# A change to a kernel

A Trainium2 kernel in raw Bass. Each change is traced through the code before it is run; then its result is given, and at the end why.

## The inputs

From the reference program:

~~~python
kernel_name = 'mk_gnn_resnorm_d4_gnn_r32_0ce99b'
~~~

The reference program's inputs, by name, type and shape:

~~~text
x: float32 [3125, 128]
src: int32 [50000]
dst: int32 [50000]
edge_attr_128: float32 [50000, 128]
edge_attr_4: float32 [50000, 4]
edge_attr_8: float32 [50000, 8]
edge_type_32: int32 [50000]
node_type_16: int32 [3125]
L0_gnn_Wk: float32 [2, 16, 128, 128]
L0_gnn_Wq: float32 [2, 16, 128, 128]
L0_gnn_Wv: float32 [2, 16, 128, 128]
L0_gnn_Wa: float32 [2, 16, 128, 128]
L0_gnn_Watt: float32 [2, 8, 32, 16, 16]
L0_gnn_Wmsg: float32 [2, 8, 32, 16, 16]
L0_gnn_pri: float32 [2, 8, 32]
L0_gnn_skip: float32 [2, 16]
L0_gnn_ln_g: float32 [2, 128]
L0_gnn_ln_b: float32 [2, 128]
L0_gnn_ff_w: float32 [128, 128]
L0_gnn_ff_b: float32 [128]
L1_gnn_We: float32 [128, 128]
L1_gnn_be: float32 [128]
L1_gnn_W1: float32 [256, 128]
L1_gnn_b1: float32 [128]
L1_gnn_W2: float32 [128, 128]
L1_gnn_b2: float32 [128]
L2_gnn_W_up_s: float32 [32, 32]
L2_gnn_W_up_v: float32 [32, 32]
L2_gnn_A1: float32 [8, 64]
L2_gnn_b1: float32 [64]
L2_gnn_A2: float32 [64, 64]
L2_gnn_b2: float32 [64]
L2_gnn_A3: float32 [64, 128]
L2_gnn_W_out_s: float32 [64, 32]
L2_gnn_W_out_v: float32 [64, 32]
L3_gnn_W1: float32 [128, 128]
L3_gnn_b1: float32 [128]
L3_gnn_g1: float32 [128]
L3_gnn_bt1: float32 [128]
L3_gnn_W2: float32 [128, 128]
L3_gnn_b2: float32 [128]
L3_gnn_g2: float32 [128]
L3_gnn_bt2: float32 [128]
~~~

## The kernel

This version passes the check below. Parts that the changes do not touch are left out, as marked.

~~~python
from contextlib import ExitStack
import concourse.bass as bass
import concourse.mybir as mybir
F32, I32, BF16, F16, U8, F32R = (
    mybir.dt.float32, mybir.dt.int32, mybir.dt.bfloat16, mybir.dt.float16, mybir.dt.uint8, mybir.dt.float32r)
ALU = mybir.AluOpType
ACT = mybir.ActivationFunctionType
AX = mybir.AxisListType
P = 128
N, E = 3125, 50000
NT = -(-N // P)
NP = NT * P
W = 512
J = W // P
G = 98
EP = G * W
# ... lines 17 to 19 left out
STREAMS, BLOCK, SEEK = 56, 8, 8
# ... lines 21 to 27 left out
NTYPES, RELS, HEADS, HS, LAYERS = 16, 32, 8, 16, 2
SLOTS = 40
# ... lines 30 to 35 left out
ROW = P + 4
WINDOWS = 32
# ... lines 38 to 45 left out
    def sb(self, name, shape, dt=F32):
        return self.stack.enter_context(self.nc.sbuf_tensor(f"{self.tag}_{name}", shape, dt))
    def ps(self, name, shape=(P, W)):
        return self.stack.enter_context(self.nc.psum_tensor(f"{self.tag}_{name}", list(shape), F32))
    def sem(self, name):
        s = self.nc.alloc_semaphore(f"{self.tag}_{name}")
        self.sems.append(s)
        return s
# ... lines 54 to 88 left out
def constants(nc, K):
    with Stage(nc, "cst") as s:
# ... lines 91 to 93 left out
        head, tile, part = s.sb("head", [P, P], I32), s.sb("tile", [P, HS], I32), s.sb("part", [P, 1], I32)
# ... lines 95 to 139 left out
def prepare(nc, K, D, hx, w):
    C = EP // P
    with Stage(nc, "idx") as s:
        searchable, typed, loaded, tiles_in, fetched, wiper, formed, opened, made = (
# ... lines 144 to 146 left out
        fine_in, turned, kept, moved, stored = (s.sem(x) for x in ("fine_in", "turned", "kept", "moved", "stored"))
        many_set, upon_set, past_set, types_set, marked_rows = (
            s.sem(x) for x in ("many_set", "upon_set", "past_set", "types_set", "marked_rows"))
        based, placed_rows, kinded, alphaed, gated, numbered, blank, sent, filled, rows_in = (
# ... lines 151 to 175 left out
        many = s.sb("many", [G, J])
# ... lines 177 to 192 left out
        bank, shift, place, base, kind, alpha = (s.ps(x) for x in ("bank", "shift", "place", "base", "kind", "alpha"))
        S = search_space(s)
# ... lines 195 to 198 left out
        def _(sp):
            sp.wait_ge(wiper, 1)
            for i in range(2):
                part = slice(i * SLOTS // 2, (i + 1) * SLOTS // 2)
# ... lines 203 to 440 left out
def load_chunks(nc, K, D, sp):
    short, whole = (G - (CHUNKS - 1) * CHUNK) * J * HEADS, (CHUNKS - 1) * CHUNK * W
    for h in range(HEADS):
        sp.dma_start(K.chunk_bias[h:P:HEADS, 0:(CHUNKS - 1) * P].rearrange("p (c i) -> p c i", i=P),
                     D.start_bias[0:whole].rearrange("(c t i) -> t c i", t=CHUNK * J, i=P)).then_inc(K.chunked, 16)
        sp.dma_start(K.chunk_bias[h:short:HEADS, (CHUNKS - 1) * P:CHUNKS * P],
                     D.start_bias[whole:EP].rearrange("(t i) -> t i", i=P)).then_inc(K.chunked, 16)
def search_space(s):
    S = Names()
    S.sought, S.weighed, S.counted, S.placed = (s.sem(x) for x in ("s_sought", "s_weighed", "s_counted", "s_placed"))
    S.seek = [s.ps(f"seek{u}") for u in range(2)]
    S.equal = [s.sb(f"equal{u}", [P, P]) for u in range(2)]
    S.found, S.again, S.away = (s.sb(x, [P, SEEK]) for x in ("found", "again", "away"))
# ... lines 454 to 463 left out
def search(nc, K, dve, S, i, turn):
# ... lines 465 to 476 left out
    part = slice(turn * SEEK, (turn + 1) * SEEK)
    dve.wait_ge(S.weighed, (i + 1) * SEEK)
    nc.vector.tensor_scalar(K.count[:, part], S.found[:, :], 256.0, None, ALU.min).then_inc(S.counted, 1)
# ... lines 480 to 482 left out
    nc.vector.tensor_tensor(S.away[:, :], K.spare[:, turn * SEEK % STREAMS:turn * SEEK % STREAMS + SEEK], K.cell[:, part], ALU.subtract).then_inc(S.counted, 1)
# ... lines 484 to 486 left out
    nc.vector.tensor_tensor(S.away[:, :], S.away[:, :], K.cell[:, part], ALU.add).then_inc(S.counted, 1)
    dve.wait_ge(S.counted, 5 * i + 5)
    nc.vector.tensor_copy(K.place[:, part], S.away[:, :]).then_inc(S.placed, 1)
# ... lines 490 to 498 left out
def project(nc, K, D, l, hx, w, wk, wv, rows, outs, seeks, turns):
    M = 3 * P
    n, tiles, RO = SLOTS // J, -(-NT // J), 4
    with Stage(nc, f"qkv{l}") as s:
        turned, copied, mapped, evac = (s.sem(x) for x in ("turned", "copied", "mapped", "evac"))
        stored = [s.sem(f"stored{u}") for u in range(RO)]
        fetched = [s.sem(f"fetched{k}") for k in range(tiles)]
# ... lines 506 to 513 left out
        S = search_space(s)
        rows_d = D.qkv.rearrange("(k j p) d -> k p j d", p=P, j=J)
        block = s.block()
        def many(k):
# ... lines 518 to 532 left out
        def _(pool):
# ... lines 534 to 538 left out
            for u in range(RO):
                pool.wait_ge(stored[u], 16 * len(range(u, n, RO)))
            for t in range(NT):
                nc.gpsimd.indirect_dma_start(rows[:, t, :], None, D.qkv,
                                             bass.IndirectOffsetOnAxis(ap=K.slot[:, t:t + 1], axis=0)).then_inc(fetched[t // J], 16)
            await_tiles(pool, turns, added)
        @block.tensor
        def _(pe):
            def flip_in(k):
                if k >= 2:
                    pe.wait_ge(copied, k - 1)
# ... lines 550 to 555 left out
            for k in range(n):
                pe.wait_ge(copied, k + 1)
                kinds = tile_kinds(nc, K, k)
                for j in range(J):
                    if k >= 1:
                        pe.wait_ge(evac, J * (k - 1) + j + 1)
                    nc.tensor.matmul(acc[j][:, 0:M], turn[k % 2][:, j * P:(j + 1) * P],
                                     w[:, bass.ds(kinds[j], 1), :].rearrange("p t o -> p (t o)"), start=True, stop=True).then_inc(mapped, 1)
# ... lines 564 to 569 left out
            for k in range(tiles):
                pe.wait_ge(fetched[k], 16 * many(k))
# ... lines 572 to 580 left out
        def _(act):
            def turn_out(k):
# ... lines 583 to 585 left out
                nc.scalar.activation(turn[k % 2][:, :], flip[k % 2][:, :], ACT.Copy).then_inc(copied, 1)
            turn_out(0)
            for k in range(n):
                if k + 1 < n:
                    turn_out(k + 1)
                if k >= RO:
                    act.wait_ge(stored[k % RO], 16 * (k // RO))
                for j in range(J):
                    act.wait_ge(mapped, J * k + j + 1)
                    nc.scalar.activation(out[k % RO][:, j, :], acc[j][:, 0:M], ACT.Copy).then_inc(evac, 1)
                act.wait_ge(evac, J * (k + 1))
                act.dma_start(rows_d[k], out[k % RO][:, :, :]).then_inc(stored[k % RO], 16)
            if l == 0:
                load_relations(act)
            for k in range(tiles):
                size = many(k) * P
# ... lines 602 to 606 left out
        def _(dve):
            for i in range(len(seeks)):
                search(nc, K, dve, S, i, seeks[i])
            dve.wait_ge(w_put, 16 * 3 * HEADS)
            nc.vector.scalar_tensor_tensor(wk[:, :, :], wk[:, :, :], float(HS) ** -0.5,
                                           pri[:, :].unsqueeze(2).broadcast_to([P, RELS, QUAD]), ALU.mult, ALU.mult).then_inc(w_scaled, 1)
def update(nc, K, D, l, hx, store, next_w, turns):
# ... lines 614 to 619 stand in the diff
            s.sem(x) for x in ("loaded", "inverted", "held", "scaled", "turned", "copied", "mapped", "lit"))
        less, mixed, counted, summed, rooted, over, shifted, normed, graded, stored = (
# ... lines 622 to 628 stand in the diff
        lift = [s.sb(f"lift{u}", [P, J, P]) for u in range(2)]
        mix = s.sb("mix", [P, SLOTS, P])
        stat = [s.sb(f"stat{u}", [P, J, 6]) for u in range(2)]
        mv = s.sb("mv", [P, SLOTS, 2])
        sd, rs, nm = (s.sb(x, [P, SLOTS]) for x in ("sd", "rs", "nm"))
# ... lines 634 to 636 left out
        STACK, R, FEATS = P // 16, 2, 4
        pairs = range(0, 3 * STACK) if l == 0 else range(3 * STACK, G // 2)
        zeroed, net_in, hid1, lit1, hid2, lit2 = (s.sem(x) for x in ("zeroed", "net_in", "hid1", "lit1", "hid2", "lit2"))
        feat_in = s.sem("feat_in")
        turned_in = [s.sem(f"turned_in{k}") for k in range(BLOCKS)]
        hid_out = [s.sem(f"hid_out{v}") for v in range(4)]
# ... lines 643 to 647 left out
        h2 = [s.sb(f"h2{v}", [P, W]) for v in range(4)]
        ph1 = [s.ps(f"ph1{v}") for v in range(R)]
        ph2 = [s.ps(f"ph2{v}") for v in range(R)]
# ... lines 651 to 656 stand in the diff
        def half(r):
            return slice(r * HALF * J, (r + 1) * HALF * J)
        def radial_pairs(k):
            return range(k * many // n, (k + 1) * many // n)
        @block.sync
        def _(sp):
# ... lines 663 to 668 left out
            for i in range(2):
# ... lines 670 to 672 left out
                sp.dma_start(a2[h, h], D.L2_gnn_A2).then_inc(net_in, 16)
                sp.dma_start(bb[h, 0:1], D.L2_gnn_b1.rearrange("(p o) -> p o", o=1)).then_inc(net_in, 16)
# ... lines 675 to 688 stand in the diff
        @block.gpsimd
        def _(pool):
# ... lines 691 to 698 stand in the diff
        @block.tensor
        def _(pe):
            def first_layer(i):
                v = pairs.start + i
# ... lines 703 to 706 left out
            def second_layer(i):
                pe.wait_ge(lit1, i + 1)
                if i >= R:
                    pe.wait_ge(lit2, i - R + 1)
                nc.tensor.matmul(ph2[i % R][:, :], a2[:, :], h1[i % R][:, :], start=True, stop=True).then_inc(hid2, 1)
            def flip_in(k):
                pe.wait_ge(scaled, k + 1)
                if k >= 2:
                    pe.wait_ge(copied, k - 1)
                for j in range(J):
                    last = nc.tensor.transpose(flip[k % 2][:, j * P:(j + 1) * P], agg[k % 2][:, j, :], K.ident[:, :])
                last.then_inc(turned, 1)
            flip_in(0)
            for k in range(n):
# ... lines 721 to 725 left out
                pe.wait_ge(copied, k + 1)
                if k >= 2:
                    pe.wait_ge(lit, k - 1)
                for j in range(J):
                    last = nc.tensor.matmul(acc[k % 2][:, j * P:(j + 1) * P], turn[k % 2][:, j * P:(j + 1) * P],
                                            w[:, bass.ds(kinds[j], 1), :].rearrange("p t o -> p (t o)"), start=True, stop=True)
# ... lines 732 to 741 left out
        def _(act):
# ... lines 743 to 747 left out
            def second_layer(i):
                act.wait_ge(hid2, i + 1)
                if i >= 4:
                    act.wait_ge(hid_out[i % 4], 16 * (i // 4))
                nc.scalar.activation(h2[i % 4][:, :], ph2[i % R][:, :], ACT.Silu, bias=bb[:, 1:2]).then_inc(lit2, 1)
            def turn_out(k):
# ... lines 754 to 756 left out
                nc.scalar.activation(turn[k % 2][:, :], flip[k % 2][:, :], ACT.Copy).then_inc(copied, 1)
# ... lines 758 to 794 left out
        def _(dve):
            nc.vector.memset(a1[:, :, :], 0.0).then_inc(zeroed, 1)
            nc.vector.memset(a2[:, :], 0.0).then_inc(zeroed, 1)
            def scale(k):
                u = k % 2
                dve.wait_ge(fetched[k], 16 * J)
                if k >= 2:
                    dve.wait_ge(scaled, k - 1)
                nc.vector.reciprocal(inv[u][:, :, :], got[k % 4][:, :, P:V]).then_inc(inverted, 1)
# ... lines 804 to 806 left out
                nc.vector.tensor_tensor(inv[u][:, :, :], inv[u][:, :, :],
                                        hx[:, part(k), P + 1:P + 2].broadcast_to([P, J, HEADS]), ALU.mult).then_inc(held, 1)
                dve.wait_ge(held, k + 1)
                nc.vector.tensor_tensor(agg[u][:, :, :].rearrange("p j (h c) -> p j h c", c=HS),
                                        got[k % 4][:, :, 0:P].rearrange("p j (h c) -> p j h c", c=HS),
                                        inv[u][:, :, :].unsqueeze(3).broadcast_to([P, J, HEADS, HS]), ALU.mult).then_inc(scaled, 1)
            def blend(k):
# ... lines 814 to 817 left out
                nc.vector.tensor_tensor(lift[u][:, :, :], lift[u][:, :, :], hx[:, part(k), 0:P], ALU.subtract).then_inc(less, 1)
# ... lines 819 to 840 left out
            def grade(k):
# ... lines 842 to 848 left out
                nc.vector.tensor_tensor(hx[:, part(k), 0:P], norm[u][:, :, :], shift[:, :].unsqueeze(1).broadcast_to([P, J, P]),
# ... lines 850 to 862 left out
            for k in range(HALF - 1, n):
                grade(k)
# ... lines 865 to 871 stand in the diff
            s.sem(x) for x in ("h_turned", "h_copied", "mapped", "added", "counted", "summed", "rooted", "over", "normed"))
        held, e_turned, e_copied, x_turned, x_copied, joined, kept = (
            s.sem(x) for x in ("held", "e_turned", "e_copied", "x_turned", "x_copied", "joined", "kept"))
        ff, we, we_turned, w_top, w_low, w_edge = (s.sb(x, [P, P]) for x in ("ff", "we", "we_turned", "w_top", "w_low", "w_edge"))
# ... lines 876 to 882 stand in the diff
        mv = [s.sb(f"mv{u}", [P, J, 2]) for u in range(2)]
        sd, rs, nm = ([s.sb(f"{x}{u}", [P, J]) for u in range(2)] for x in ("sd", "rs", "nm"))
        fold, h_flip, e_flip, x_flip = (s.ps(x) for x in ("fold", "h_flip", "e_flip", "x_flip"))
        acc, res = ([s.ps(f"{x}{u}") for u in range(2)] for x in ("acc", "res"))
        block = s.block()
        def tiles(k):
            return slice(k * J, min(NT, k * J + J))
        def many(k):
            return tiles(k).stop - tiles(k).start
        @block.sync
        def _(sp):
# ... lines 894 to 900 left out
            for i in range(MARKS):
                sp.dma_start(K.same[:, i * (EP // MARKS):(i + 1) * (EP // MARKS)],
                             D.same[i * (EP // MARKS):(i + 1) * (EP // MARKS)].partition_broadcast(P)).then_inc(marked, 16)
            sp.wait_ge(marked, 16 * MARKS)
        @block.gpsimd
# ... lines 906 to 925 stand in the diff
                    pe.wait_ge(added, k - 1)
# ... lines 927 to 933 left out
                for j in range(m):
                    last = nc.tensor.transpose(e_flip[:, j * P:(j + 1) * P], scaled[u][:, j, :], K.ident[:, :])
                last.then_inc(e_turned, 1)
            def join(k):
                u, m = k % 2, many(k)
# ... lines 939 to 941 left out
                for j in range(m):
                    last = nc.tensor.transpose(x_flip[:, j * P:(j + 1) * P], x[:, k * J + j, :], K.ident[:, :])
# ... lines 944 to 956 left out
            nc.tensor.transpose(fold[:, 0:P], we[:, :], K.ident[:, :]).then_inc(flipped, 1)
# ... lines 958 to 967 left out
        def _(act):
# ... lines 969 to 978 left out
            for k in range(n):
# ... lines 980 to 983 left out
                nc.scalar.activation(h_turn[u][:, 0:m * P], h_flip[:, 0:m * P], ACT.Copy).then_inc(h_copied, 1)
# ... lines 985 to 1002 left out
        def _(dve):
            def keep(k):
                m = many(k)
# ... lines 1006 to 1015 left out
            dve.wait_ge(refolded, 2)
# ... lines 1017 to 1026 stand in the diff
                    dve.wait_ge(normed, k - 1)
                nc.vector.tensor_tensor(total[u][:, 0:m, :], acc[u][:, 0:m * P].rearrange("p (t d) -> p t d", d=P),
# ... lines 1029 to 1051 left out
def next_rows(nc, K, D, tag, x, cols=None, weight=None, through=None, rows=None, scale=None, dram=None, final=None):
    with Stage(nc, tag) as s:
# ... lines 1054 to 1057 left out
        x_turned, x_copied, joined, kept, stored = (s.sem(x) for x in ("x_turned", "x_copied", "joined", "kept", "stored"))
# ... lines 1059 to 1061 left out
        got = s.sb("got", [P, NT, P]) if cols is None else None
        put = s.sb("put", [P, NT, P]) if dram is not None else rows
        x_turn = [s.sb(f"x_turn{u}", [P, W]) for u in range(2)]
        scaled, total = ([s.sb(f"{x}{u}", [P, J, P]) for u in range(2)] for x in ("scaled", "total"))
# ... lines 1066 to 1074 left out
        def tiles(k):
            return slice(k * J, min(NT, k * J + J))
        def many(k):
            return tiles(k).stop - tiles(k).start
        @block.sync
        def _(sp):
# ... lines 1081 to 1088 left out
            if dram is not None:
                view = dram.rearrange("(t p) d -> p t d", p=P)
                for k in range(n):
                    sp.wait_ge(kept, k + 1)
                    sp.dma_start(view[:, tiles(k), :], put[:, tiles(k), :]).then_inc(stored, 16)
                sp.wait_ge(stored, 16 * n)
            if final is not None:
                full = N // P
                view = final[0:full * P, :].rearrange("(t p) d -> p t d", p=P)
                for k in range(n):
                    sp.wait_ge(normed, k + 1)
                    if k < n - 1:
                        sp.dma_start(view[:, tiles(k), :], x[:, tiles(k), :]).then_inc(stored, 16)
                    else:
                        sp.dma_start(final[full * P:N, :], x[0:N - full * P, full, :]).then_inc(stored, 16)
                sp.wait_ge(stored, 16 * n)
        if cols is None:
            @block.gpsimd
            def _(pool):
                for t in range(NT):
                    nc.gpsimd.indirect_dma_start(got[:, t, :], None, D.sums,
                                                 bass.IndirectOffsetOnAxis(ap=K.end[:, t:t + 1], axis=0)).then_inc(sums_in[t // J], 16)
# ... lines 1111 to 1222 left out
def adjacency(nc, K, D, tag, rows, out, spare, low_part, relu_bias=None, prepare=None, residual=None, residual_bias=None):
    R = 4
    with Stage(nc, tag) as s:
        cells_in = [s.sem(f"cells_in{r}") for r in range(R)]
        used, ended, taken, tipped, copied, summed, numbered, hot, loaded, done, padded = (
# ... lines 1228 to 1250 left out
        def part(c):
            return slice(c * W, min(N, c * W + W))
        def tiles(k):
            return slice(k * J, min(NT, k * J + J))
# ... lines 1255 to 1303 left out
        def _(pe):
# ... lines 1305 to 1311 left out
            for i in range(NT):
# ... lines 1313 to 1318 left out
                for own in (high, low):
                    for c in range(n):
                        if i == NT - 1 and own is low and c == 0:
                            pe.wait_ge(taken, 1)
                            nc.tensor.transpose(ext[0:STREAMS, P:2 * P], ends[:, :], K.ident[:, :]).then_inc(tipped, 1)
                        last = add(i, c, own)
                last.then_inc(used, 1)
            pe.wait_ge(copied, 1)
# ... lines 1327 to 1332 left out
        def _(dve):
# ... lines 1334 to 1367 left out
            nc.vector.tensor_tensor(span_low[:, :], ext[0:STREAMS, P:2 * P], span_high[:, :].bitcast(F32), ALU.subtract).then_inc(copied, 1)
# ... lines 1369 to 1393 left out
        nc.gpsimd.indirect_dma_start(D.matrix, bass.IndirectOffsetOnAxis(ap=K.place[:, col:col + 1], axis=0),
                                     K.count[:, col:col + 1], None, compute_op=ALU.add).then_inc(added[b % BLOCKS], 16)
# ... lines 1396 to 1398 left out
def relation_table(nc, K, D, tag, wk, wv, key, value, query, turns, mark_chunks):
    Q = 4
    with Stage(nc, tag) as s:
        product, evac_low, evac_high = (s.sem(x) for x in ("product", "evac_low", "evac_high"))
        node_in, scattered = s.sem("node_in"), s.sem("scattered")
        stored = [s.sem(f"stored{q}") for q in range(Q)]
        kv = [s.sb(f"kv{u}", [P, 2, P]) for u in range(2)]
        part = [s.sb(f"part{q}", [P, RELS // Q, 2 * P]) for q in range(Q)]
        bank = [s.ps(f"bank{i}") for i in range(8)]
# ... lines 1408 to 1424 left out
        def _(sp):
            def tile(t):
                for q in range(Q):
                    sp.wait_ge(evac_low, t * 8 + 2 * q + 2)
                    sp.wait_ge(evac_high, t * 8 + 2 * q + 2)
                    sp.dma_start(table[bass.ds(t, 1), :, q * 8:q * 8 + 8, :].rearrange("t p r d -> (t p) r d"),
                                 part[q][:, :, :]).then_inc(stored[q], 16)
            for t in range(NT):
                tile(t)
            for q in range(Q):
                sp.wait_ge(stored[q], 16 * NT)
        def tiles(eng, tile):
            tile(0, 0)
            tile(1, 1)
            with eng.Fori(1, NT // 2) as q:
                tile(2 * q, 0)
                tile(2 * q + 1, 1)
            if NT % 2:
                tile(NT - 1, 0)
        @block.vector
        def _(dve):
            def tile(t, u):
                for c in range(8):
                    dve.wait_ge(product, t * 16 + c // 2 * 4 + c % 2 + 1)
                    if not (isinstance(t, int) and t == 0):
                        dve.wait_ge(stored[c // 2], t * 16)
# ... lines 1451 to 1453 left out
            if mark_chunks:
                dve.wait_ge(K.chunked, 32 * HEADS)
# ... lines 1456 to 1458 left out
        def _(act):
            def load(t, u):
                if not (isinstance(t, int) and t < 2):
                    act.wait_ge(product, (t - 1) * 16)
                nc.scalar.activation(kv[u][:, 0, :], key[:, bass.ds(t * P, P)], ACT.Copy).then_inc(node_in, 1)
                nc.scalar.activation(kv[u][:, 1, :], value[:, bass.ds(t * P, P)], ACT.Copy).then_inc(node_in, 1)
            def tile(t, u):
                for c in range(8):
# ... lines 1467 to 1469 left out
                    if not (isinstance(t, int) and t == 0):
                        act.wait_ge(stored[c // 2], t * 16)
# ... lines 1472 to 1491 left out
def attention(nc, K, D, tag, l, spare, turns):
    V = P + HEADS
    WIDE = V + P
    RR, RS, RQ, RM, RO, RE, LAG = 12, 11, 8, 5, 3, 2, 6
# ... lines 1496 to 1502 stand in the diff
        ranked = [s.sem(f"ranked{k}") for k in range(RQ)]
        tails_in = [s.sem(f"tails_in{i}") for i in range(2)]
        alike, expanded, multiplied, reduced, turned, rising, topped, centred, exped = (
            s.sem(x) for x in ("alike", "expanded", "multiplied", "reduced", "turned", "rising", "topped", "centred", "exped"))
        back, tallied, picked, spread, weighed, shared, summed, copied, kept = (
            s.sem(x) for x in ("back", "tallied", "picked", "spread", "weighed", "shared", "summed", "copied", "kept"))
# ... lines 1509 to 1511 left out
        joined, lifted, flipped, fixed, sent, held = (s.sem(x) for x in ("joined", "lifted", "flipped", "fixed", "sent", "held"))
# ... lines 1513 to 1521 left out
        logit = [s.sb(f"logit{u}", [P, CHUNK * J * HEADS]) for u in range(2)]
# ... lines 1523 to 1529 left out
        message = [s.sb(f"message{u}", [P, J, WIDE]) for u in range(RM)]
        out = [s.sb(f"out{k}", [P, J, WIDE]) for k in range(RO)]
        edge_stat = s.sb("edge_stat", [P, 4, TILES])
        edge_sum = [s.sb(f"edge_sum{i}", [P, 2, TILES]) for i in range(l + 1)]
        fix = message[0][0:G, :, :]
# ... lines 1535 to 1537 left out
        desk = s.ps("desk")
        own_ranks = [desk[:, u * J * CHUNK:(u + 1) * J * CHUNK].rearrange("p (j k) -> p j k", j=J) for u in range(2)]
# ... lines 1540 to 1547 stand in the diff
        joins, run_edge, more = hall[11][:, 0:TILES], hall[12], hall[13][:, 0:TILES]
        closing = [edge_sum[0][:, 0, :], edge_stat[:, 2, :]] + [x[:, 0, :] for x in edge_sum[1:]]
        tails = [rows[8 + i][0:G, :, :].rearrange("p j (f d) -> p j f d", f=2) for i in range(l + 1)]
        block = s.block()
        def width(c):
            return min(G - c * CHUNK, CHUNK) * J * HEADS
# ... lines 1554 to 1562 stand in the diff
        def _(sp):
            sp.dma_start(queries[:, 0:NT, :], D.query_rows.rearrange("(t p) d -> p t d", p=P)).then_inc(queries_in, 16)
            for g in range(G + LAG + 4):
# ... lines 1566 to 1572 left out
                if h >= 0 and wide(h):
                    if h >= RM:
                        sp.wait_ge(summed, J * (h - RM + 1))
# ... lines 1576 to 1582 stand in the diff
                    sp.dma_start(tails[i][:, j, :, :], ends_d[i][j]).then_inc(tails_in[i], 16)
        @block.gpsimd
        def _(pool):
            for g in range(G):
                if g >= RR:
                    pool.wait_ge(shared, g - RR + 1)
                for j in range(J):
                    t = g * J + j
# ... lines 1591 to 1609 stand in the diff
            def expand(g):
                window = tile_windows(nc, K, g)
# ... lines 1612 to 1615 left out
                for j in range(J):
                    nc.tensor.matmul(pq[g % 2][:, j * P:(j + 1) * P], near[g % RE][:, j, :],
                                     queries[:, bass.ds(window[j], 1), :].rearrange("p t d -> p (t d)"), start=True, stop=False)
                    last = nc.tensor.matmul(pq[g % 2][:, j * P:(j + 1) * P], far[g % RE][:, j, :],
                                            queries[:, 1:WINDOWS + 1, :][:, bass.ds(window[j], 1), :].rearrange("p t d -> p (t d)"), start=False, stop=True)
                last.then_inc(expanded, 1)
            def turn(c):
# ... lines 1623 to 1625 left out
                nc.tensor.transpose(pt[c % 2][0:width(c), 0:P], logit[c % 2][:, 0:width(c)], K.ident[:, :]).then_inc(turned, 1)
            def turn_back(c):
                pe.wait_ge(exped, c + 1)
                n = width(c)
                nc.tensor.transpose(pt[c % 2][:, P:P + n], weight[c % 2][0:n, :], K.ident[0:n, 0:n]).then_inc(back, 1)
# ... lines 1631 to 1636 left out
            def add_up(h):
                pe.wait_ge(shared, h + 1)
                pe.wait_ge(weighed, h + 1)
                if wide(h):
                    pe.wait_ge(edge_in[h % RM], 16 * len([x for x in range(h % RM, h + 1, RM) if wide(x)]))
                if h >= 2:
                    pe.wait_ge(copied, copies(h - 1))
                for j in range(J):
                    if wide(h):
                        nc.tensor.matmul(po[2][:, j * P:(j + 1) * P], mate[h % RS][:, j, :], message[h % RM][:, j, V:WIDE],
                                         start=True, stop=True)
                    if h >= 1:
                        pe.wait_ge(copied, copies(h - 1) + j // 2 + 1)
                    nc.tensor.matmul(po[j // 2][:, j % 2 * V:(j % 2 + 1) * V], mate[h % RS][:, j, :], message[h % RM][:, j, 0:V],
# ... lines 1651 to 1666 left out
            for i in range(l + 1):
                pe.wait_ge(tails_in[i], 16 * J)
                for f in range(2):
                    if i:
                        pe.wait_ge(gathered, f + 1)
                    for j in range(J):
                        last = nc.tensor.transpose(pq[f][:, j * G:(j + 1) * G], tails[i][:, j, f, :], K.ident[0:G, 0:G])
                    last.then_inc(tipped, 1)
            pe.wait_ge(joined, 14)
            pe.wait_ge(copied, copies(G))
            for i in range(2 + l):
                if i == 2:
                    pe.wait_ge(added_up, 5)
                for j in range(J):
                    last = nc.tensor.transpose(po[i][0:G, j * P:(j + 1) * P], closing[i][:, j:TILES:J], K.ident[:, :])
                last.then_inc(flipped, 1)
        @block.scalar
        def _(act):
# ... lines 1685 to 1708 left out
            def weigh(h):
# ... lines 1710 to 1713 left out
                at = h % CHUNK * J * HEADS
                nc.scalar.activation(message[h % RM][:, :, P:V], by_edge[c % 2][:, at:at + J * HEADS].rearrange("p (j n) -> p j n", n=HEADS),
                                     ACT.Copy).then_inc(weighed, 1)
            def put_out(h):
# ... lines 1718 to 1724 stand in the diff
                                         ACT.Copy).then_inc(copied, 1)
# ... lines 1726 to 1734 stand in the diff
                nc.scalar.activation(edge_stat[:, :, c * HS:c * HS + n],
                                     pt[c % 2][:, 2 * P:2 * P + 4 * HS].rearrange("p (q t) -> p q t", q=4)[:, :, 0:n], ACT.Copy).then_inc(kept, 1)
# ... lines 1737 to 1766 left out
            nc.scalar.activation(fix[:, :, 0:P], po[0][0:G, :].rearrange("p (j d) -> p j d", j=J), ACT.Copy).then_inc(fixed, 1)
            act.wait_ge(flipped, 2)
            nc.scalar.activation(fix[:, :, P:V], po[1][0:G, 0:W:HS].rearrange("p (j n) -> p j n", j=J), ACT.Copy).then_inc(fixed, 1)
            if l:
                act.wait_ge(flipped, 3)
                nc.scalar.activation(fix[:, :, V:WIDE], po[2][0:G, :].rearrange("p (j d) -> p j d", j=J), ACT.Copy).then_inc(fixed, 1)
        @block.vector
        def _(dve):
# ... lines 1775 to 1790 left out
            def score(g):
                dve.wait_ge(rows_in[g % RR], 16 * J * (g // RR + 1))
# ... lines 1793 to 1912 left out
def graph_layers(nc, K, D, tag, x, first, sums, normal, low_part, diagonal):
    R = 4
    with Stage(nc, tag) as s:
        cells_in = [s.sem(f"cells_in{r}") for r in range(R)]
        used, ended, taken, tipped, copied, summed, evened, counted, pooled, rooted, coined = (
            s.sem(x) for x in ("used", "ended", "taken", "tipped", "copied", "summed", "evened", "counted", "pooled", "rooted", "coined"))
# ... lines 1919 to 1941 left out
        def part(c):
            return slice(c * W, min(N, c * W + W))
        def whole(c):
            return slice(c * W, min(NP, c * W + W))
        def tiles(k):
            return slice(k * J, min(NT, k * J + J))
# ... lines 1948 to 2059 left out
        def _(dve):
# ... lines 2061 to 2076 left out
            for l in range(2):
# ... lines 2078 to 2116 left out
                else:
                    link(nc.vector.tensor_scalar(diagonal[:, :], K.ident[:, :], gain[:, 1:2], None, ALU.mult))
                    for c in range(1, n, 2):
                        nc.vector.tensor_scalar(normal[:, whole(c)], sums[:, whole(c)], off[:, 1:2], None, ALU.add).then_inc(moved, 1)
def messages(nc, K, D, tag, down):
    RR, RS, RO = 8, 8, 6
    with Stage(nc, tag) as s:
        rows_in = [s.sem(f"rows_in{k}") for k in range(RR)]
        hidden_in, out_y_in = ([s.sem(f"{x}{k}") for k in range(RS)] for x in ("hidden_in", "out_y_in"))
        stored = [s.sem(f"stored{k}") for k in range(RO)]
        indexed, loaded, ones_set, dimmed, scaled, turned, upcopied, radial, multiplied, mapped, graded, added, scanned, turned_back, copied = (
            s.sem(x) for x in ("indexed", "loaded", "ones_set", "dimmed", "scaled", "turned", "upcopied", "radial", "multiplied",
# ... lines 2129 to 2133 left out
        hidden = [s.sb(f"hidden{k}", [P, W]) for k in range(RS)]
# ... lines 2135 to 2147 left out
        sums = D.sums.rearrange("(g j p) d -> g p j d", j=J, p=P)
        block = s.block()
        @block.sync
        def _(sp):
# ... lines 2152 to 2157 left out
            for g in range(G):
# ... lines 2159 to 2161 left out
                for n in range(2):
                    sp.dma_start(hidden[k][n * 64:n * 64 + 64, :],
                                 D.hidden[g % 2 * 64:g % 2 * 64 + 64, g // 2 * W:(g // 2 + 1) * W]).then_inc(hidden_in[k], 16)
# ... lines 2165 to 2168 left out
        def _(pool):
            pool.wait_ge(indexed, 16)
            for g in range(G):
                if g >= RR:
                    pool.wait_ge(dimmed, g - RR + 1)
                    pool.wait_ge(scaled, g - RR + 1)
                for j in range(J):
                    t = g * J + j
                    nc.gpsimd.indirect_dma_start(rows[g % RR][:, j, :], None, D.rows,
                                                 bass.IndirectOffsetOnAxis(ap=src[:, t:t + 1], axis=0)).then_inc(rows_in[g % RR], 16)
        @block.tensor
        def _(pe):
# ... lines 2181 to 2188 left out
            def weigh(g):
                pe.wait_ge(hidden_in[g % RS], 32 * (g // RS + 1))
                if g >= 1:
                    pe.wait_ge(multiplied, 2 * g)
                for n in range(2):
                    half = slice(n * 64, n * 64 + 64)
                    nc.tensor.matmul(pr[n][:, :], a3[half, :], hidden[g % RS][half, :], start=True, stop=True).then_inc(radial, 1)
            def turn_back(g):
                pe.wait_ge(scanned, g + 1)
                if g >= 1:
                    pe.wait_ge(copied, g)
# ... lines 2200 to 2222 left out
        def _(act):
            def dim(g):
                act.wait_ge(rows_in[g % RR], 16 * J * (g // RR + 1))
# ... lines 2226 to 2236 left out
            def copy_out(g):
                k = g % RO
                act.wait_ge(turned_back, g + 1)
                if g >= RO:
                    act.wait_ge(stored[k], 16 * (g // RO))
                nc.scalar.activation(out[k][:, :, :].rearrange("p j d -> p (j d)"), pback[:, :], ACT.Copy).then_inc(copied, 1)
                act.wait_ge(copied, g + 1)
                act.dma_start(sums[g], out[k][:, :, :]).then_inc(stored[k], 16)
# ... lines 2245 to 2259 left out
            for k in range(RO):
                act.wait_ge(stored[k], 16 * len(range(k, G, RO)))
        @block.vector
        def _(dve):
            for k in range(RS):
                nc.vector.memset(out_y[k][0:32, :], 1.0).then_inc(ones_set, 1)
            def scale(g):
                dve.wait_ge(rows_in[g % RR], 16 * J * (g // RR + 1))
                if g >= 2:
                    dve.wait_ge(turned, 2 * (g - 1))
                nc.vector.tensor_tensor(sc[g % 2][1][:, :, :].rearrange("p j (b c) -> p j b c", c=32),
                                        rows[g % RR][:, :, :].rearrange("p j (b c) -> p j b c", c=32),
                                        edge[:, g, :, 1:5].unsqueeze(3).broadcast_to([P, J, 4, 32]), ALU.mult).then_inc(scaled, 1)
# ... lines 2273 to 2308 left out
def build(nc, D, out):
    def dram(name, shape, dt=F32):
        return nc.dram_tensor(name, shape, dt).ap()
    D.same = dram("same", (EP,), U8)
    D.start_bias = dram("start_bias", (EP,), BF16)
    D.rank = dram("rank", (EP,), U8)
    D.degree = dram("degree", (NP,))
    D.scale = dram("scale", (NP,))
# ... lines 2317 to 2328 stand in the diff
        def sb(name, shape, dt=F32, st=stack):
            return st.enter_context(nc.sbuf_tensor(name, shape, dt))
        K.ident, K.mean, K.spread = (sb(x, [P, P]) for x in ("ident", "meanm", "spread"))
        K.mask16 = sb("mask16", [P, HS])
        K.eps, K.ones, K.pid, K.far_pid = (sb(x, [P, 1]) for x in ("eps", "ones", "pid", "far_pid"))
        K.end, K.node_rank = sb("end", [P, NT], I32), sb("node_rank", [P, NT], I32)
        K.windows = sb("windows", [1, G], I32)
        K.degree, K.has = sb("degree_sb", [P, NT]), sb("has", [P, NT])
        K.all_ones = sb("all_ones", [P, P])
        K.before, K.upto, K.spare = sb("before", [P, P]), sb("upto", [P, P]), sb("spare", [P, STREAMS + SEEK])
        K.cell, K.count, K.place = sb("cell", [P, TILES]), sb("count", [P, TILES], F16), sb("place", [P, TILES], I32)
        K.ident16 = sb("ident16", [P, P], F16)
        K.last = sb("last", [STREAMS, 1])
        K.isd_rows, K.slot = sb("isd_rows", [P, NT]), sb("slot", [P, NT], I32)
        constants(nc, K)
        with ExitStack() as inner:
            wide = sb("wide", [P, (WINDOWS + 1) * P], st=inner)
            hx = sb("hx", [P, SLOTS, ROW], st=inner)
            K.end_slot = sb("end_slot", [P, SLOTS], I32, st=inner)
            K.kvrow, K.first_end = sb("kvrow", [P, TILES], I32, st=inner), sb("first_end", [G, J], I32, st=inner)
            K.rank_own, K.link, K.cont = sb("rank_own", [P, J, G], st=inner), sb("link", [P, TILES], st=inner), sb("cont", [P, TILES], st=inner)
            K.chunk_bias, K.chunk_same = (sb(x, [P, CHUNKS * P + 1], BF16, st=inner) for x in ("chunk_bias", "chunk_same"))
            K.kinds, K.alpha = sb("kinds", [P, SLOTS // J], I32, st=inner), sb("alpha", [P, LAYERS, SLOTS], st=inner)
            K.cleared, K.wiped, K.chunked = (nc.alloc_semaphore(x) for x in ("cleared", "wiped", "chunked"))
            K.zero = wide
# ... lines 2354 to 2356 left out
            prepare(nc, K, D, hx, w)
            for l in range(LAYERS):
# ... lines 2359 to 2361 left out
                project(nc, K, D, l, hx, w, wk, wv, rows, (key, value), SEEKS[l], COUNTS[f"qkv{l}"])
# ... lines 2363 to 2383 left out
        K.isd, diagonal = sb("isd", [P, NP]), sb("diagonal", [P, P])
        rows = sb("h_rows", [P, NT, P])
# ... lines 2386 to 2393 left out
def kernel(**inputs):
# ... lines 2395 to 2397 left out
    def padded(a, n, fill=0):
        wide = np.full(a.shape[:-1] + (n,), fill, a.dtype)
# ... lines 2400 to 2403 left out
    last = np.concatenate([np.full(1, -1, dst.dtype), dst.reshape(STREAMS, -1)[:-1, -1]])
    last = np.stack([last, EXT + np.arange(STREAMS, dtype=dst.dtype)], 1)
# ... lines 2406 to 2424 left out
    D = Names()
    for name, a in arrays.items():
        ap = nc.dram_tensor(f"in_{name}", a.shape, mybir.dt.from_np(a.dtype), kind="ExternalInput").ap()
        D.__dict__[name] = ap
    D.l3 = [(D.L3_gnn_W1, D.L3_gnn_b1, D.L3_gnn_g1, D.L3_gnn_bt1), (D.L3_gnn_W2, D.L3_gnn_b2, D.L3_gnn_g2, D.L3_gnn_bt2)]
# ... lines 2430 to 2433 left out
~~~

## The check

Each version is built for the chip and then run in the instruction-level simulator with its race detector on. The run must end, and the outputs must be finite and agree with the reference within bounds. A version can fail by a data race, a semaphore race, a deadlock, NaN or inf, wrong values, a read of memory that it has not written, or a refusal by the build. The simulator fills memory that was never written with NaN and refuses most reads of bytes that still belong to an earlier tile.

## Change 1, to the kernel above

~~~diff
--- before.py
+++ after.py
@@ -614,6 +614,7 @@
     n = SLOTS // J
     HALF = n // 2
     V = P + HEADS
+    OWN = V + (P if store else 0)
     with Stage(nc, f"upd{l}") as s:
         fetched = [s.sem(f"fetched{k}") for k in range(n)]
         loaded, inverted, held, scaled, turned, copied, mapped, lit = (
@@ -622,7 +623,7 @@
             s.sem(x) for x in ("less", "mixed", "counted", "summed", "rooted", "over", "shifted", "normed", "graded", "stored"))
         w = s.sb("w", [P, NTYPES, P])
         gain, shift = s.sb("gain", [P, P]), s.sb("shift", [P, P])
-        got = [s.sb(f"got{u}", [P, J, V]) for u in range(4)]
+        got = [s.sb(f"got{u}", [P, J, OWN]) for u in range(4)]
         inv = [s.sb(f"inv{u}", [P, J, HEADS]) for u in range(2)]
         agg = [s.sb(f"agg{u}", [P, J, P]) for u in range(2)]
         turn = [s.sb(f"turn{u}", [P, W]) for u in range(2)]
@@ -651,6 +652,7 @@
         feats = range(pairs.start // STACK, -(-pairs.stop // STACK))
         many = len(pairs)
         out = D.h_slots.rearrange("(k j p) d -> k p j d", p=P, j=J)
+        edges_out = [s.sem(f"edges_out{u}") for u in range(4)]
         block = s.block()
         def part(k):
             return slice(k * J, k * J + J)
@@ -675,14 +677,20 @@
                 sp.dma_start(bb[h, 1:2], D.L2_gnn_b2.rearrange("(p o) -> p o", o=1)).then_inc(net_in, 16)
             if next_w is not None:
                 load_projection(nc, K, D, sp, l + 1, next_w)
-            for i in range(many):
-                v = pairs.start + i
-                sp.wait_ge(lit2, i + 1)
-                sp.dma_start(D.hidden[:, v * W:(v + 1) * W], h2[i % 4][:, :]).then_inc(hid_out[i % 4], 16)
+            for k in range(n):
+                if store:
+                    sp.wait_ge(fetched[k], 16 * J)
+                    sp.dma_start(out[k][:, :, P:2 * P], got[k % 4][:, :, V:OWN]).then_inc(edges_out[k % 4], 16)
+                for i in radial_pairs(k):
+                    v = pairs.start + i
+                    sp.wait_ge(lit2, i + 1)
+                    sp.dma_start(D.hidden[:, v * W:(v + 1) * W], h2[i % 4][:, :]).then_inc(hid_out[i % 4], 16)
             if store:
+                for u in range(4):
+                    sp.wait_ge(edges_out[u], 16 * len(range(u, n, 4)))
                 for k in range(n):
                     sp.wait_ge(graded, k + 1)
-                    sp.dma_start(out[k], hx[:, part(k), 0:P]).then_inc(stored, 16)
+                    sp.dma_start(out[k][:, :, 0:P], hx[:, part(k), 0:P]).then_inc(stored, 16)
                 sp.wait_ge(stored, 16 * n)
             for u in range(4):
                 sp.wait_ge(hid_out[u], 16 * len(range(u, many, 4)))
@@ -691,8 +699,10 @@
             for k in range(n):
                 if k >= 4:
                     pool.wait_ge(scaled, k - 3)
+                    if store:
+                        pool.wait_ge(edges_out[k % 4], 16 * (k // 4))
                 for t in range(k * J, k * J + J):
-                    nc.gpsimd.indirect_dma_start(got[k % 4][:, t % J, :], None, D.att_sums,
+                    nc.gpsimd.indirect_dma_start(got[k % 4][:, t % J, :], None, D.att_sums[l],
                                                  bass.IndirectOffsetOnAxis(ap=K.end_slot[:, t:t + 1], axis=0)).then_inc(fetched[k], 16)
             count_tiles(nc, K, D, pool, turns, turned_in)
             await_tiles(pool, turns, turned_in)
@@ -865,7 +875,7 @@
 def first_rows(nc, K, D, tag, x, out):
     with Stage(nc, tag) as s:
         n = -(-NT // J)
-        hidden_in, edges_in = ([s.sem(f"{x}{k}") for k in range(n)] for x in ("hidden_in", "edges_in"))
+        rows_in = [s.sem(f"rows_in{k}") for k in range(n)]
         x_in, loaded, flipped, unfolded, folded, refolded = (
             s.sem(x) for x in ("x_in", "loaded", "flipped", "unfolded", "folded", "refolded"))
         h_turned, h_copied, mapped, added, counted, summed, rooted, over, normed = (
@@ -876,7 +886,7 @@
         be = s.sb("be", [P, 1])
         ff_bias, be_wide, w_degree = (s.sb(x, [P, P]) for x in ("ff_bias", "be_wide", "w_degree"))
         marked, widened, biased = s.sem("marked"), s.sem("widened"), s.sem("biased")
-        h_rows, e_rows = s.sb("h_rows", [P, NT, P]), s.sb("e_rows", [P, NT, P])
+        pair_rows = s.sb("pair_rows", [P, NT, 2 * P])
         h_turn, e_turn, x_turn = ([s.sb(f"{x}{u}", [P, W]) for u in range(2)] for x in ("h_turn", "e_turn", "x_turn"))
         scaled, total = ([s.sb(f"{x}{u}", [P, J, P]) for u in range(2)] for x in ("scaled", "total"))
         stat = [s.sb(f"stat{u}", [P, J, 6]) for u in range(2)]
@@ -906,20 +916,17 @@
         def _(pool):
             for k in range(n):
                 for t in range(tiles(k).start, tiles(k).stop):
-                    nc.gpsimd.indirect_dma_start(h_rows[:, t, :], None, D.h_slots,
-                                                 bass.IndirectOffsetOnAxis(ap=K.slot[:, t:t + 1], axis=0)).then_inc(hidden_in[k], 16)
-                for t in range(tiles(k).start, tiles(k).stop):
-                    nc.gpsimd.indirect_dma_start(e_rows[:, t, :], None, D.sums,
-                                                 bass.IndirectOffsetOnAxis(ap=K.end[:, t:t + 1], axis=0)).then_inc(edges_in[k], 16)
+                    nc.gpsimd.indirect_dma_start(pair_rows[:, t, :], None, D.h_slots,
+                                                 bass.IndirectOffsetOnAxis(ap=K.slot[:, t:t + 1], axis=0)).then_inc(rows_in[k], 16)
         @block.tensor
         def _(pe):
             def settle(k):
                 u, m = k % 2, many(k)
-                pe.wait_ge(hidden_in[k], 16 * m)
+                pe.wait_ge(rows_in[k], 16 * m)
                 if k >= 1:
                     pe.wait_ge(h_copied, k)
                 for j in range(m):
-                    last = nc.tensor.transpose(h_flip[:, j * P:(j + 1) * P], h_rows[:, k * J + j, :], K.ident[:, :])
+                    last = nc.tensor.transpose(h_flip[:, j * P:(j + 1) * P], pair_rows[:, k * J + j, 0:P], K.ident[:, :])
                 last.then_inc(h_turned, 1)
                 pe.wait_ge(h_copied, k + 1)
                 if k >= 2:
@@ -1017,10 +1024,10 @@
             dve.wait_ge(biased, 1)
             for k in range(n):
                 u, m = k % 2, many(k)
-                dve.wait_ge(edges_in[k], 16 * m)
+                dve.wait_ge(rows_in[k], 16 * m)
                 if k >= 2:
                     dve.wait_ge(e_turned, k - 1)
-                nc.vector.tensor_tensor(scaled[u][:, 0:m, :], e_rows[:, tiles(k), :],
+                nc.vector.tensor_tensor(scaled[u][:, 0:m, :], pair_rows[:, tiles(k), P:2 * P],
                                         K.has[:, tiles(k)].unsqueeze(2).broadcast_to([P, m, P]), ALU.mult).then_inc(held, 1)
                 dve.wait_ge(mapped, k + 1)
                 if k >= 2:
@@ -1496,7 +1503,7 @@
     with Stage(nc, tag) as s:
         rows_in = [s.sem(f"rows_in{k}") for k in range(RR)]
         queries_in = s.sem("queries_in")
-        stored, edge_stored = ([s.sem(f"{x}{k}") for k in range(RO)] for x in ("stored", "edge_stored"))
+        stored = [s.sem(f"stored{k}") for k in range(RO)]
         edge_in = [s.sem(f"edge_in{k}") for k in range(RM)]
         opened = s.sem("opened")
         turned_in = [s.sem(f"turned_in{k}") for k in range(BLOCKS)]
@@ -1540,8 +1547,9 @@
         pid = desk[:, 2 * J * CHUNK:2 * J * CHUNK + 1]
         shares = [desk[:, P + u * P:2 * P + u * P] for u in range(2)]
         edges_d = D.ea_rows.rearrange("(g j p) d -> g p j d", j=J, p=P)
-        sums, edge_sums = (x.rearrange("(g j p) d -> g p j d", j=J, p=P) for x in (D.att_sums, D.sums))
-        ends_d = [x.rearrange("(g j p) d -> j g p d", j=J, p=P)[:, :, 0:P:P - 1, 0:P] for x in (D.att_sums, D.sums)]
+        OWN = WIDE if l else V
+        sums = D.att_sums[l].rearrange("(g j p) d -> g p j d", j=J, p=P)
+        ends_d = [D.att_sums[l].rearrange("(g j p) d -> j g p d", j=J, p=P)[:, :, 0:P:P - 1, x:x + P] for x in (0, V)[:l + 1]]
         hall = [rows[i // 2][:, :, :].rearrange("p j d -> p (j d)")[:, i % 2 * W:i % 2 * W + TILES + 1] for i in range(14)]
         peak, run_sum, run_den = hall[0], hall[1], hall[2]
         decay, share, own, past, peer, mine, less_own = (x[:, 0:TILES] for x in hall[3:10])
@@ -1554,9 +1562,7 @@
         def final(c):
             return min(G, c * CHUNK + CHUNK)
         def wide(h):
-            return h % LAYERS == l
-        def stores(h, k):
-            return len([x for x in range(k, h, RO) if wide(x)])
+            return l == LAYERS - 1
         def copies(h):
             return 2 * h + len([x for x in range(h) if wide(x)])
         @block.sync
@@ -1576,7 +1582,6 @@
                     sp.dma_start(message[h % RM][:, :, V:WIDE], edges_d[h]).then_inc(edge_in[h % RM], 16)
             for k in range(RO):
                 sp.wait_ge(stored[k], 16 * len(range(k, G, RO)))
-                sp.wait_ge(edge_stored[k], 16 * stores(G, k))
             sp.wait_ge(shared, G)
             for i in range(l + 1):
                 for j in range(J):
@@ -1591,19 +1596,13 @@
                     nc.gpsimd.indirect_dma_start(rows[g % RR][:, j, :], None, D.table,
                                                  bass.IndirectOffsetOnAxis(ap=K.kvrow[:, t:t + 1], axis=0)).then_inc(rows_in[g % RR], 16)
             count_tiles(nc, K, D, pool, turns, turned_in)
-            pool.wait_ge(tails_in[0], 16 * J)
+            for i in range(l + 1):
+                pool.wait_ge(tails_in[i], 16 * J)
+            pool.wait_ge(fixed, 2 + l)
             for j in range(J):
-                if j == 0:
-                    pool.wait_ge(fixed, 2)
-                nc.gpsimd.indirect_dma_start(D.att_sums, bass.IndirectOffsetOnAxis(ap=K.first_end[:, j:j + 1], axis=0),
-                                             fix[:, j, 0:V], None).then_inc(sent, 16)
-            if l:
-                pool.wait_ge(tails_in[1], 16 * J)
-                pool.wait_ge(fixed, 3)
-                for j in range(J):
-                    nc.gpsimd.indirect_dma_start(D.sums, bass.IndirectOffsetOnAxis(ap=K.first_end[:, j:j + 1], axis=0),
-                                                 fix[:, j, V:WIDE], None).then_inc(sent, 16)
-            pool.wait_ge(sent, 16 * J * (l + 1))
+                nc.gpsimd.indirect_dma_start(D.att_sums[l], bass.IndirectOffsetOnAxis(ap=K.first_end[:, j:j + 1], axis=0),
+                                             fix[:, j, 0:OWN], None).then_inc(sent, 16)
+            pool.wait_ge(sent, 16 * J)
             await_tiles(pool, turns, turned_in)
         @block.tensor
         def _(pe):
@@ -1718,7 +1717,6 @@
                 k = h % RO
                 if h >= RO:
                     act.wait_ge(stored[k], 16 * (h // RO))
-                    act.wait_ge(edge_stored[k], 16 * stores(h, k))
                 for i in range(2):
                     act.wait_ge(summed, J * h + 2 * i + 2)
                     nc.scalar.activation(out[k][:, 2 * i:2 * i + 2, 0:V], po[i][:, 0:2 * V].rearrange("p (j d) -> p j d", j=2),
@@ -1726,9 +1724,7 @@
                 if wide(h):
                     nc.scalar.activation(out[k][:, :, V:WIDE], po[2][:, :].rearrange("p (j d) -> p j d", j=J), ACT.Copy).then_inc(copied, 1)
                 act.wait_ge(copied, copies(h + 1))
-                act.dma_start(sums[h], out[k][:, :, 0:V]).then_inc(stored[k], 16)
-                if wide(h):
-                    act.dma_start(edge_sums[h], out[k][:, :, V:WIDE]).then_inc(edge_stored[k], 16)
+                act.dma_start(sums[h], out[k][:, :, 0:OWN]).then_inc(stored[k], 16)
             def keep(c):
                 n = width(c) // HEADS
                 act.wait_ge(spread, c + 1)
@@ -2317,12 +2313,12 @@
     D.query_rows = dram("query_rows", (NP, P))
     D.matrix = dram("matrix", (NP * AW + (STREAMS + SEEK) * P, 1), F16)
     D.table = dram("table", (NP * RELS, 2 * P))
-    D.att_sums = dram("att_sums", (EP, P + HEADS))
+    D.att_sums = [dram(f"att_sums{l}", (EP, P + HEADS + (P if l == LAYERS - 1 else 0))) for l in range(LAYERS)]
     D.sums = dram("sums", (EP, P))
     D.rows = dram("rows", (NP, P))
     D.slots = dram("slots", (SLOTS * P, ROW))
     D.qkv = dram("qkv", (SLOTS * P, 3 * P))
-    D.h_slots = dram("h_slots", (SLOTS * P, P))
+    D.h_slots = dram("h_slots", (SLOTS * P, 2 * P))
     D.hidden = dram("hidden", (P, EP // 2))
     K = Names()
     with ExitStack() as stack:
~~~

### Trace

1. The hunks, in order.
   - update: `OWN = V + (P if store else 0)`, where V=136; `got` widens from [P,4,136] to [P,4,264] when `store`.
   - update: four new `edges_out` semaphores. The sync loop is regrouped by k and stores `got[..V:OWN]` into `h_slots` columns 128:256. The node store is narrowed to columns 0:128.
   - update, pool: an extra `edges_out` wait; the gather reads `D.att_sums[l]`.
   - first_rows: `h_rows` and `e_rows` become `pair_rows` [P,NT,256]; one gather by `K.slot`; one semaphore list `rows_in`.
   - attention: `edge_stored` is removed, `sums` and `ends_d` point into `D.att_sums[l]`, and `wide(h)` becomes `l == LAYERS - 1`.
   - attention: sync drops the edge wait, pool scatters one combined row, and `put_out` issues one store.
   - build: `att_sums` is a list with widths 136 and 264; `h_slots` is 256 wide.

2. Slots of `got` in update, with n=10. For k=0..3 pool has no reuse wait. At k=4 it waits `scaled` >= 1 and `edges_out[0]` >= 16. At k=9 it waits `scaled` >= 6 and `edges_out[1]` >= 32, which are the stores of k=1 and k=5. Sync issues store k only after `sp.wait_ge(fetched[k], 16 * J)`, so two stores on one `edges_out[u]` are never in flight together. Final counts: `len(range(u,10,4))` = 3,3,2,2, which equals the trips. This pairing closes both WAR and counting.

3. Can sync stall pool into a cycle? After store k, sync waits `lit2` for `radial_pairs(k)`. Pool can run four blocks ahead of the stores. The ACT loop is left out, but a lag of one or two blocks in it would still find its gathers issued. No cycle follows from the printed lines.

4. The two halves of `h_slots`: edges go to P:2P, nodes to 0:P, so the bytes are disjoint. Sync waits for all `edges_out` and `stored` before its end. All 10*4*128 = 5120 rows get both halves, matching SLOTS*P, so first_rows reads written memory. `pair_rows` has the same bytes as the two old tensors together. `rows_in[k]` is raised once per tile, 16*m in all, which is what both PE and DVE wait for. Slices 0:P and P:2P match the old shapes.

5. Edge rows: `att_sums[l]` is gathered through `K.end_slot`, then through `K.slot`, where before `K.end` indexed `D.sums` directly. How `end_slot` was built is left out, yet the node sums already took that path for the same nodes. The `D.sums` tensor stays for `messages`, which writes it through `sums[g]`.

6. Attention tails. For l=0, `ends_d` has one entry at columns 0:128; for l=1 the second is 136:264, within width 264. Sync waits each `stored[k]` before reading tails, and one store now covers all columns, so the missing `edge_stored` wait loses nothing here. Pool waits `tails_in[i]` for all i, then `fixed` >= 2+l. ACT raises `fixed` twice, plus once under `if l:`. The source `fix[:, j, 0:OWN]` is thus fully written: 0:P, P:V and, for l=1, V:WIDE. `sent` reaches 4*16, as waited.

7. `out[k]` reuse: at h=3, ACT waits `stored[0]` >= 16, the one store that read `out[0]`. At h=97, k=1, the wait is 16*32 for stores h=1,...,94, 32 in number. Before the store, `act.wait_ge(copied, copies(h + 1))` covers all three copies. Correct.

8. `message` slots for l=1: RM=5, every h loads edges. At h=5 sync waits `summed` >= J*1, so add_up(0) is over. PE waits `edge_in[h % RM]` at 16 times the wide visits, 16*2 for h=5. Correct.

9. `po[2]` now takes a result at every h in l=1; before, every second h. `copies(h)` becomes 3h. PE in `add_up(h)` has `if h >= 2: pe.wait_ge(copied, copies(h - 1))` and then, for j=0, `nc.tensor.matmul(po[2][:, j * P:(j + 1) * P], ...)`. The wait `copies(h - 1) + j // 2 + 1` stands after that matmul. Is the previous content of `po[2]` read by then?
   - h=1: no `copied` wait precedes the j=0 matmul. `po[2]` of h=0 is read by the third copy of put_out(0), which brings `copied` to 3.
   - h=2: the wait is copied >= 3, meaning put_out(0) only. The read of h=1 brings it to 6.
   - h=50: the wait is 147; the read of h=49 brings it to 150. Even the later waits in the trip reach only 148 for j=0,1 and 149 for j=2,3.
   - h=97: the wait is 288, where 291 is needed.
   With the old alternation the previous wide step was h-2, whose copy is the last counted in `copies(h-1)`; the count was exact then.

10. Does another line order them? PE also waits `shared` and `weighed` at h+1. `weighed` comes from ACT, so if ACT issued weigh(h) after put_out(h-1), the self-wait `copied, copies(h + 1)` in put_out would carry the order. The ACT main loop is left out. The waits on `copied` for `po[0]` and `po[1]` at counts inside put_out(h-1) would be superfluous under such an order; their step-by-step form points to ACT issuing weigh(h) before put_out(h-1). `shared` may come from another engine's row work, and no printed line ties it to the copy. The `edge_in` and `summed` waits reach back five steps only.

11. Consequence: PE may overwrite columns 0:128 of `po[2]` while ACT has yet to read the result of h-1. This is the same bank and the same quadrants; the Trainium skill's page on PSUM says a TensorE write and a ScalarE read of one bank and quadrant must be kept apart by a semaphore. The last closing transposes into `po[2]` wait `copies(G)` = 294 and are sound.

12. Space: `got` grows by 4*4*128*4 = 8 KiB per partition in the storing layer; the total cannot be formed from the printed lines. Operands stay legal: DMA touches only SBUF and DRAM.

13. Ranking: the unordered reuse of `po[2]` in layer 1, first possible at h=1, is the one fault found. It depends on ACT's unprinted order, which the surviving fine waits suggest does not cover it. Everything else closes. The race detector is expected to report the PE write against the ACT read before any value is compared.

Verdict before the run: it fails with a data race (chance of passing: 24 in 100).

### Result

The version failed with a data race.

~~~text
PsumBankConflict: PSUM bank conflict (core 0): PE WRITE(att1_po_edge) and the earlier Activation READ(att1_po_edge) both use PSUM bank 6, partitions 0-31, and nothing orders them: the earlier instruction is Activation instruction #1507 and engine PE is only synchronized with Activation instructions through #1504.
Prior Instruction I-36167 : ACT Activation out=[dt.float32@att1_out0_set+136:[[1056, 128], [264, 4], [1, 128]]] in=[dt.float32@att1_po_edge_set:[[512, 128], [1, 512]], 0, 1, 0] func=ActivationFunctionType.Copy  update:S[att1_copied]++1
Current Instruction I-27107 :  PE Matmult wait:S[att1_edge_in1]>=16 out=[dt.float32@att1_po_edge_set:[[512, 128], [1, 128]]] in=[dt.float32@att1_message1_set+136:[[1056, 128], [1, 128]], dt.float32@att1_mate1_set:[[512, 128], [1, 128]]] start_tensor_calc=True stop_tensor_calc=True tile_size=(128, 128) tile_position=(0, 0) 
~~~

## Trying a fix

Step 9 found it: `att1_po_edge` is `po[2]`, and `edge_in1` >= 16 with `message1` marks PE's matmul at h=1, unordered after ACT's read #1507 (PE knows ACT through #1504). A repair must wait for `copies(h)` before that write, at every wide h >= 1.

~~~diff
--- before.py
+++ after.py
@@ -1641,4 +1641,6 @@
                 if h >= 2:
                     pe.wait_ge(copied, copies(h - 1))
+                if h >= 1 and wide(h):
+                    pe.wait_ge(copied, copies(h))
                 for j in range(J):
                     if wide(h):
~~~

At h=1 the new wait is 3 and at h=97 it is 291, so the third copy of `put_out(h - 1)` is over before `po[2]` is written. That copy needs only `summed` up to J*h, raised by the earlier `add_up`, and it directly follows the two copies PE already awaited, so no cycle is expected. The remaining risk is a second fault in left-out lines, such as another count built on alternating wide steps. Chance of passing: 82 in 100.

The patched version passed the check.

The run confirms that the patched version passes in the simulator; it was not run on a chip. The patch cures the fault. In layer 1 it gives up overlap of `add_up(h)`'s matmuls with the copies of `put_out(h - 1)` and makes the finer `copied` waits redundant. "needs only `summed`" is too narrow: `put_out` also waits for `stored` once `h >= RO`. That `summed` is "raised by the earlier `add_up`" rests on left-out lines.

## Why change 1 failed

A semaphore has to order a TensorE write after a ScalarE read of the same bank and quadrant; the Trainium skill's PSUM page states it, with collision errors and wrong data as the outcome. On a chip the run can end that way when the two overlap (not run). Before the change, `h % LAYERS == l` put wide steps two apart, so `copies(h - 1)` counted the copy of h-2, the last read of `po[2]`.

The trace in hindsight. The forecast of a data race was right. Step 9 decided it, and its counts hold on recounting: no wait at h=1, 147 against 150 at h=50, 288 against 291 at h=97.

Step 10 inferred the order of ACT's main loop, which is left out, from the form of PE's printed waits. The message settles the point that matters: at h=1 neither `weighed` nor `shared` carries PE past ACT's edge copy. Which increment PE's last synchronization with ACT came from is not shown. Step 3 also leaned on ACT's unprinted loop; the patched version's pass supports it, in the simulator only. The trace named no second fault, and the run of the patched version showed none.

To carry over. When a change alters which steps write a PSUM bank, recompute which evacuation each semaphore threshold now covers, at the first reuse as well, and check that a wait which covers the last read, directly or through other waits, stands before the next matmul into that bank and quadrant.
